# Moving the projected-row copy to ScalarE, early sign masks, and new homes for the scratch views in the two-layer attention kernel

A Trainium2 kernel in raw Bass, reviewed for correctness before it was run.

## The reference

~~~python
import numpy as np
import jax
import jax.numpy as jnp
def _softmax(x, axis=-1):
    return jax.nn.softmax(x, axis=axis)
def _gelu(x):
    return jax.nn.gelu(x, approximate=True)
def _silu(x):
    return jax.nn.silu(x)
def _sigmoid(x):
    return jax.nn.sigmoid(x)
def _layernorm(x, axis=-1, eps=1e-05):
    m = jnp.mean(x, axis=axis, keepdims=True)
    v = jnp.var(x, axis=axis, keepdims=True)
    return (x - m) / jnp.sqrt(v + eps)
def _scatter_add(tgt, idx, src, axis=0):
    return tgt.at[idx].add(src)
def _segment_sum(src, seg, n):
    return jax.ops.segment_sum(src, seg, n)
kernel_name = 'mk_adj_resnorm_d2_adj_r2_16d374'
def setup_inputs(seed: int=0):
    np.random.seed(seed)
    _w = jnp.asarray
    def _rec_inputs():
        import jax
        import jax.numpy as jnp
        _gk = jax.random.key(seed)
        x = -9.806e-05 + 1 * jax.random.normal(jax.random.fold_in(_gk, 1), (8192, 64), jnp.float32)
        _w = (1.0 + jnp.arange(8192, dtype=jnp.float32)) ** (-0.5)
        _w = _w / _w.mean()
        _pij = jnp.clip(0.000488281 * _w[:, None] * _w[None, :], 0.0, 1.0)
        _a = jax.random.uniform(jax.random.fold_in(_gk, 2), (8192, 8192)) < _pij
        adj = _a.astype(jnp.int32)
        return (x, adj)
    x, adj = _rec_inputs()
    def _L0_gnn_setup():
        import jax, jax.numpy as jnp
        import numpy as np
        ALPHA = 0.2
        MASK_VAL = -9000000000000000.0
        key = jax.random.key(seed)
        k1, k2, k3 = jax.random.split(key, 3)
        N, D = (4096, 64)
        h = jax.random.normal(k1, (N, D), dtype=jnp.float32)
        adj = jax.random.randint(k2, (N, N), 0, 2, dtype=jnp.int32)
        a = jax.random.normal(k3, (2 * D, 1), dtype=jnp.float32) * (1.414 / np.sqrt(D))
        return {'h': h, 'adj': adj, 'a': a}
    _L0_gnn_all = _L0_gnn_setup()
    _L0_gnn_in = {k: v for k, v in _L0_gnn_all.items() if k in ('a',)}
    del _L0_gnn_all
    def _L1_gnn_setup():
        import jax, jax.numpy as jnp
        import numpy as np
        N = 4096
        F_IN = 64
        F_OUT = 64
        NEG_SLOPE = 0.01
        MASK_FILL = -1000000000000.0
        key = jax.random.key(seed)
        k1, k2, k3, k4 = jax.random.split(key, 4)
        x = jax.random.normal(k1, (N, F_IN), dtype=jnp.float32)
        adj_matrix = jax.random.randint(k2, (N, N), 0, 2, dtype=jnp.int32)
        W = jax.random.normal(k3, (F_IN, F_OUT), dtype=jnp.float32) * (1.0 / np.sqrt(F_IN))
        a = jax.random.normal(k4, (2 * F_IN, 1), dtype=jnp.float32) * (1.0 / np.sqrt(2 * F_IN))
        return {'x': x, 'adj_matrix': adj_matrix, 'W': W, 'a': a}
    _L1_gnn_all = _L1_gnn_setup()
    _L1_gnn_in = {k: v for k, v in _L1_gnn_all.items() if k in ('W', 'a')}
    del _L1_gnn_all
    return {'x': x, 'adj': adj, 'L0_gnn_a': _L0_gnn_in['a'], 'L1_gnn_W': _L1_gnn_in['W'], 'L1_gnn_a': _L1_gnn_in['a']}
def reference(x, adj, L0_gnn_a, L1_gnn_W, L1_gnn_a):
    import jax
    import jax.numpy as jnp
    def _L0_gnn_ref(h, adj, a):
        import jax, jax.numpy as jnp
        import numpy as np
        ALPHA = 0.2
        MASK_VAL = -9000000000000000.0
        D = h.shape[1]
        wh1 = h @ a[:D, :]
        wh2 = h @ a[D:, :]
        e = wh1 + wh2.T
        e = jnp.where(e > 0, e, ALPHA * e)
        scores = jnp.where(adj > 0, e, MASK_VAL)
        attention = jax.nn.softmax(scores, axis=1)
        h_prime = attention @ h
        return jax.nn.relu(h_prime)
    def _L1_gnn_ref(x, adj_matrix, W, a):
        import jax, jax.numpy as jnp
        import numpy as np
        N = 4096
        F_IN = 64
        F_OUT = 64
        NEG_SLOPE = 0.01
        MASK_FILL = -1000000000000.0
        h = x @ W
        a1 = a[:F_OUT, 0]
        a2 = a[F_OUT:, 0]
        f1 = h @ a1
        f2 = h @ a2
        e = jax.nn.leaky_relu(f1[:, None] + f2[None, :], NEG_SLOPE)
        e = jnp.where(adj_matrix > 0, e, MASK_FILL)
        attention = jax.nn.softmax(e, axis=1)
        h_prime = attention @ h
        return jax.nn.elu(h_prime)
    x = _layernorm(x + _L0_gnn_ref(x, adj, L0_gnn_a), axis=-1)
    x = _layernorm(x + _L1_gnn_ref(x, adj, L1_gnn_W, L1_gnn_a), axis=-1)
    return x
_drawn_inputs = setup_inputs
def setup_inputs(seed=0):
    import zlib
    import numpy as np
    out = dict(_drawn_inputs(seed))
    spreads = {}
    factors = {}
    for name, (base, spread) in spreads.items():
        noise = np.random.default_rng([zlib.crc32(name.encode()), seed]).standard_normal(out[name].shape)
        drawn = base * np.exp(spread * noise) if base else spread * noise
        out[name] = jnp.asarray(drawn.astype(out[name].dtype))
    for name, factor in factors.items():
        out[name] = (out[name] * factor).astype(out[name].dtype)
    return out
~~~

## The kernel before

This version passed the check below.

~~~python
import numpy as np
import concourse.bass as bass
from concourse import mybir
from contextlib import ExitStack
FP32 = mybir.dt.float32
BF16 = mybir.dt.bfloat16
FP16 = mybir.dt.float16
INT16 = mybir.dt.int16
UINT16 = mybir.dt.uint16
INT32 = mybir.dt.int32
ALU = mybir.AluOpType
ACT = mybir.ActivationFunctionType
AX = mybir.AxisListType
P = 128
N = 8192
F = 64
FE = F + 1
BLOCKS = N // P
GROUPS = 8
GB = BLOCKS // GROUPS
GN = GB * P
JB = 4
BATCHES = BLOCKS // JB
UNROLL = 4
QUADS = BATCHES // UNROLL
CONSTS = 8 * 16
PARTS_PER_QUAD = GROUPS // QUADS
PARTS = 3
HALF = GB // 2
BANK = 512
HUGE = 2.0 ** 100
PLUS_BITS = 0x3C00
EPS = 1e-5
SLOPES = (0.2, 0.01)
ADJ_SLOTS, S1_SLOTS, S2_SLOTS = 4, 2, 4
SLOTS = (S1_SLOTS, S2_SLOTS)
LB = GROUPS * BATCHES
LAYER_FREES = 2 + 2 * GROUPS
SUM_AFTER = 0
ROOT_AFTER_XT = 5
ELU_AFTER, ROOT_AFTER = 6, 10
FREE = 1
FINISH_STEPS = (16, 17)
def build(nc, x_rows, x_cols, adj_t, a0_row, a0, a1, w, w_t, out):
    ctx = ExitStack()
    def sb(name, shape, dt=FP32):
        return ctx.enter_context(nc.sbuf_tensor(name, shape, dt))
    def sem(name):
        return ctx.enter_context(nc.semaphore(name))
    with ctx:
        x_sb = sb("x_sb", [P, BLOCKS, F])
        h_sb = sb("h_sb", [P, BLOCKS, FE])
        hs_sb = sb("hs_sb", [P, BLOCKS, 2, PARTS, FE], BF16)
        u_row = sb("u_row", [P, N])
        adj_sb = sb("adj_sb", [P, ADJ_SLOTS, JB, GN], BF16)
        sign_sb = sb("sign_sb", [P, S2_SLOTS, JB, GN], FP16)
        s1_sb = sb("s1_sb", [P, S1_SLOTS, JB, GN], BF16)
        s2_sb = sign_sb[:, :, :, :].bitcast(BF16)
        stage = sb("stage", [P, GB, 2, FE])
        stage_2 = sb("stage_2", [P, GB, 2, FE])
        num = stage_2[:, :, 0, :]
        tmp = stage_2[:, :, 1, :]
        xt_sb = s1_sb[:, :, :, :].rearrange("p k j i -> p (k j i)").bitcast(FP32)\
            .rearrange("p (c n) -> p c n", c=GROUPS)
        product = sign_sb[:, 2:4, :, :].rearrange("p k j i -> p (k j i)").bitcast(FP32)\
            .rearrange("p (b f) -> p b f", b=BLOCKS)
        hsum_group = sign_sb[:, 1, :, :].rearrange("p j i -> p (j i)").bitcast(FP32)[:, 0:GROUPS * FE]\
            .rearrange("p (c f) -> p c f", c=GROUPS)
        ident = sb("ident", [P, P])
        ones = sb("ones", [P, P])
        a_row = sb("a_row", [P, 2, F])
        a0_sb = sb("a0_sb", [P, 2])
        w_ext = sb("w_ext", [P, F + 2])
        a_wide = [sb("a0_wide", [P, P]), sb("a1_wide", [P, P])]
        a1_sb = sb("a1_sb", [F, 2])
        w_t_sb = sb("w_t_sb", [F, 2, F])
        uv = sb("uv", [P, BLOCKS, 2])
        v_huge = sb("v_huge", [P, BLOCKS])
        fac = sb("fac", [P, 4, BLOCKS])
        peak = sb("peak", [P, BLOCKS])
        vmax_part = sb("vmax_part", [P, 1])
        vmax_one = sb("vmax_one", [1, 1])
        vmax = sb("vmax", [P, 1])
        hsum_part = sb("hsum_part", [P, FE])
        hsum = sb("hsum", [P, FE])
        small = sb("small", [P, 6, GB])
        acc = ctx.enter_context(nc.psum_tensor("acc", [P, GB, BANK], FP32))
        consts_loaded = sem("consts_loaded")
        x_loaded = sem("x_loaded")
        xt_loaded = sem("xt_loaded")
        ident_made = sem("ident_made")
        adj_loaded = [sem(f"adj_loaded{i}") for i in range(ADJ_SLOTS)]
        w_projected = sem("w_projected")
        w_ready = sem("w_ready")
        xt_made = sem("xt_made")
        xt_copied = sem("xt_copied")
        u_made = sem("u_made")
        h_made = sem("h_made")
        v_ready = sem("v_ready")
        u_copied = sem("u_copied")
        h_copied = sem("h_copied")
        stat_in = sem("stat_in")
        stat_out = sem("stat_out")
        exp_in = sem("exp_in")
        exp_out = sem("exp_out")
        vector_step = sem("vector_step")
        parts_ready = sem("parts_ready")
        stage_filled = sem("stage_filled")
        part_made = sem("part_made")
        sign_ready = sem("sign_ready")
        adj_read = sem("adj_read")
        masks_ready = sem("masks_ready")
        masks_used = sem("masks_used")
        half_summed = sem("half_summed")
        first_copied = sem("first_copied")
        acc_free = sem("acc_free")
        mid_added = sem("mid_added")
        stage_read = sem("stage_read")
        elu_in = sem("elu_in")
        elu_out = sem("elu_out")
        norm_in = sem("norm_in")
        norm_ln = sem("norm_ln")
        norm_out = sem("norm_out")
        rows_ready = sem("rows_ready")
        out_sent = sem("out_sent")
        block = ctx.enter_context(nc.Block())
        def of_group(g):
            return bass.ds(g * GB, GB)
        sums = acc[:, :, 0:2 * PARTS * FE].rearrange("p b (s t f) -> p b s t f", s=2, t=PARTS)
        def u_banks(layer, c):
            first = 2 * (c % 4) if layer == 0 else 2 + 2 * (c % 2)
            return acc[:, first:first + 2, :]
        h_banks = acc[:, 6:8, :].rearrange("p r (m c) -> p r m c", m=HALF)
        @block.gpsimd
        def _(pool):
            pool.memset(ident[:, :], 0.0).then_inc(ident_made, 1)
            pool.wait_ge(ident_made, 1)
            pool.affine_select(out=ident[:, :], in_=ident[:, :], compare_op=ALU.not_equal, fill=1.0,
                               base=0, pattern=[[-1, P]], channel_multiplier=1).then_inc(ident_made, 1)
            def load(batch, k):
                pool.dma_start(adj_sb[:, k, :, :].rearrange("p j i -> p (j i)"),
                               adj_t[bass.ds(batch * P, P), :]).then_inc(adj_loaded[k], 16)
            pool.wait_ge(x_loaded, 16)
            pool.wait_ge(xt_loaded, 16)
            for layer in range(2):
                if layer == 0:
                    for k in range(ADJ_SLOTS):
                        load(k, k)
                with pool.Fori(1 - layer, LB // UNROLL) as q:
                    for k in range(UNROLL):
                        pool.wait_ge(adj_read, layer * LB + q * UNROLL + k + 1 - ADJ_SLOTS)
                        load(q * UNROLL + k, k)
        @block.sync
        def _(sp):
            for half in range(2):
                rows = slice(half * F, (half + 1) * F)
                sp.dma_start(a0_sb[rows, :], a0).then_inc(consts_loaded, 16)
                sp.dma_start(w_ext[rows, 0:F], w).then_inc(consts_loaded, 16)
                sp.dma_start(w_t_sb[:, half, :], w_t).then_inc(consts_loaded, 16)
            sp.dma_start(a1_sb[:, :], a1).then_inc(consts_loaded, 16)
            sp.dma_start(a_row[:, :, :].rearrange("p k f -> p (k f)"), a0_row.to_broadcast([P, 2 * F]))\
                .then_inc(consts_loaded, 16)
            sp.dma_start(x_sb[:, :, :], x_rows).then_inc(x_loaded, 16)
            with sp.Fori(0, GROUPS) as g:
                sp.wait_ge(rows_ready, FREE + GROUPS + g + 1)
                sp.dma_start(out[:, of_group(g), :], x_sb[:, of_group(g), :]).then_inc(out_sent, 16)
            sp.wait_ge(out_sent, 16 * GROUPS)
        @block.tensor
        def _(pe):
            pe.sem_inc(masks_used, S2_SLOTS)
            pe.wait_ge(consts_loaded, CONSTS)
            nc.tensor.matmul(acc[:, 7, 0:2], w_t_sb[:, :, :].rearrange("k r m -> k (r m)"), a1_sb[:, :],
                             start=True, stop=True).then_inc(w_projected, 1)
            pe.wait_ge(w_ready, 1)
            pe.wait_ge(ident_made, 2)
            def project_u(layer, c):
                for half in range(2):
                    rows = slice(half * F, (half + 1) * F)
                    ins = nc.tensor.matmul(u_banks(layer, c)[:, half, :], a_wide[layer][rows, :],
                                           xt_sb[rows, c, :], start=True, stop=True)
                ins.then_inc(u_made, 1)
            def transpose(c):
                pe.wait_ge(rows_ready, FREE + c + 1)
                for m in range(HALF):
                    ins = nc.tensor.transpose(
                        acc[:, c % 2, m * P:(m + 1) * P],
                        x_sb[:, c * GB + 2 * m:c * GB + 2 * m + 2, :].rearrange("p b f -> p (b f)"), ident[:, :])
                ins.then_inc(xt_made, 1)
            def project_h(c):
                for m in range(HALF):
                    for half in range(2):
                        rows = slice(half * F, (half + 1) * F)
                        ins = nc.tensor.matmul(h_banks[:, half, m, 0:F + 2], xt_sb[rows, c, m * P:(m + 1) * P],
                                               w_ext[rows, :], start=True, stop=True)
                ins.then_inc(h_made, 1)
            def prepare(layer):
                if layer == 0:
                    pe.wait_ge(xt_loaded, 16)
                    for c in range(GROUPS):
                        if c >= 4:
                            pe.wait_ge(u_copied, c - 3)
                        project_u(layer, c)
                else:
                    pe.wait_ge(acc_free, LAYER_FREES)
                    transpose(0)
                    transpose(1)
                    for c in range(GROUPS):
                        pe.wait_ge(xt_copied, c + 1)
                        if c >= 2:
                            pe.wait_ge(u_copied, GROUPS + c - 1)
                        project_u(layer, c)
                        if c >= 1:
                            pe.wait_ge(h_copied, 1 + c)
                        project_h(c)
                        if c + 2 < GROUPS:
                            transpose(c + 2)
                pe.wait_ge(stat_in, 2 * layer + 1)
                nc.tensor.transpose(acc[0:1, 0, 0:P], vmax_part[:, :], ident[:, :])
                nc.tensor.matmul(acc[:, 1, 0:FE], ones[:, :], hsum_part[:, :], start=True, stop=True)\
                    .then_inc(stat_out, 1)
                pe.wait_ge(stat_in, 2 * layer + 2)
                nc.tensor.matmul(acc[:, 0, P:P + 1], ones[0:1, :], vmax_one[:, :], start=True, stop=True)\
                    .then_inc(stat_out, 1)
            def quad(layer, g, q, first=False, last=False):
                for k in range(UNROLL):
                    batch = q * UNROLL + k
                    if k % 2 == 0:
                        pe.wait_ge(parts_ready, FREE + layer * GROUPS + PARTS_PER_QUAD * q + k // 2 + 1)
                    pe.wait_ge(masks_ready, layer * LB + g * BATCHES + batch + 1)
                    for b in range(GB):
                        if first and k == 0 and b % HALF == 0:
                            pe.wait_ge(acc_free, layer * LAYER_FREES + 2 * g + 1 + b // HALF)
                        for j in range(JB):
                            for s, mask in enumerate((s1_sb, s2_sb)):
                                ins = nc.tensor.matmul(
                                    acc[:, b, s * PARTS * FE:(s + 1) * PARTS * FE],
                                    mask[:, k % SLOTS[s], j, b * P:(b + 1) * P],
                                    hs_sb[:, bass.ds(batch * JB + j, 1), s, :, :].rearrange(
                                        "p o t f -> p (o t f)"),
                                    start=first and k == 0 and j == 0 and s == 0,
                                    stop=last and k == UNROLL - 1 and j == JB - 1 and s == 1,
                                    skip_group_check=True)
                        if last and k == UNROLL - 1 and b == HALF - 1:
                            ins.then_inc(half_summed, 1)
                    ins.then_inc(masks_used, 1)
            for layer in range(2):
                prepare(layer)
                with pe.Fori(0, GROUPS) as g:
                    quad(layer, g, 0, first=True)
                    with pe.Fori(1, QUADS - 1) as q:
                        quad(layer, g, q)
                    quad(layer, g, QUADS - 1, last=True)
        @block.scalar
        def _(act):
            def sign(layer, g, batch):
                k = batch % S2_SLOTS
                act.wait_ge(masks_used, layer * LB + g * BATCHES + batch + 1)
                first_target = (g + batch) * GN - batch * GN
                for j in range(JB):
                    ins = nc.scalar.activation(sign_sb[:, k, j, :], u_row[:, bass.ds(first_target, GN)], ACT.Sign,
                                               bias=v_huge[:, bass.ds(batch * JB + j, 1)])
                ins.then_inc(sign_ready, 1)
            def round_parts(layer, pair, part):
                for k, buffer in enumerate((stage, stage_2)):
                    act.wait_ge(stage_filled, 2 * PARTS * (layer * GROUPS // 2 + pair) + 2 * part + k + 1)
                    nc.scalar.copy(hs_sb[:, of_group(2 * pair + k), :, part, :], buffer[:, :, :, :])\
                        .then_inc(part_made if part < PARTS - 1 else parts_ready, 1)
            def copy_first(layer, g):
                done = layer * GROUPS + g
                act.wait_ge(stage_read, FREE + done)
                for half in range(2):
                    if half == 0:
                        act.wait_ge(half_summed, done + 1)
                    else:
                        act.wait_ge(masks_used, S2_SLOTS + layer * LB + (g + 1) * BATCHES)
                    banks = slice(half * HALF, (half + 1) * HALF)
                    nc.scalar.copy(stage[:, banks, :, :], sums[:, banks, :, 0, :]).then_inc(first_copied, 1)
            def elu_exp(g):
                act.wait_ge(elu_in, g + 1)
                nc.scalar.activation(num[:, :, 0:F], num[:, :, 0:F], ACT.Exp).then_inc(elu_out, 1)
            def norm_root(layer, g):
                done = layer * GROUPS + g
                act.wait_ge(norm_in, done + 1)
                nc.scalar.activation(small[:, 3, :], small[:, 2, :], ACT.Ln).then_inc(norm_ln, 1)
                act.wait_ge(norm_ln, done + 1)
                nc.scalar.activation(small[:, 3, :], small[:, 3, :], ACT.Exp, scale=-0.5).then_inc(norm_out, 1)
            for layer in range(2):
                if layer == 0:
                    act.dma_start(xt_sb, x_cols).then_inc(xt_loaded, 16)
                    act.wait_ge(x_loaded, 16)
                    nc.scalar.copy(h_sb[:, :, 0:F], x_sb[:, :, :]).then_inc(h_copied, 1)
                else:
                    for c in range(GROUPS):
                        act.wait_ge(xt_made, c + 1)
                        nc.scalar.copy(xt_sb[:, c, :], acc[:, c % 2, :]).then_inc(xt_copied, 1)
                        if c == ROOT_AFTER_XT:
                            norm_root(0, GROUPS - 1)
                act.wait_ge(u_copied, (layer + 1) * GROUPS)
                act.wait_ge(v_ready, layer + 1)
                sign(layer, 0, 0)
                act.wait_ge(exp_in, layer + 1)
                nc.scalar.activation(fac[:, :, :], fac[:, :, :], ACT.Exp).then_inc(exp_out, 1)
                for part in range(PARTS):
                    round_parts(layer, 0, part)
                for batch in range(BATCHES):
                    q, k = divmod(batch, UNROLL)
                    if batch > 0:
                        sign(layer, 0, batch)
                    if q < QUADS - 1 and k > 0:
                        round_parts(layer, q + 1, k - 1)
                with act.Fori(1, GROUPS) as g:
                    for batch in range(BATCHES):
                        sign(layer, g, batch)
                        if batch == SUM_AFTER + 1:
                            copy_first(layer, g - 1)
                        if batch == ELU_AFTER and layer == 1:
                            elu_exp(g - 1)
                        if batch == ROOT_AFTER:
                            norm_root(layer, g - 1)
                copy_first(layer, GROUPS - 1)
                if layer == 1:
                    elu_exp(GROUPS - 1)
                    norm_root(layer, GROUPS - 1)
        @block.vector
        def _(dve):
            count = [0]
            def link(ins, base=None):
                count[0] += 1
                ins.then_inc(vector_step, 1)
                dve.wait_ge(vector_step, count[0] if base is None else base + count[0])
            def wide(ap, n, dim=2):
                shape = [P, GB, n]
                return ap.unsqueeze(dim).to_broadcast(shape)
            tt, ts, stt = nc.vector.tensor_tensor, nc.vector.tensor_scalar, nc.vector.scalar_tensor_tensor
            for free in (stage_read, parts_ready, rows_ready):
                dve.sem_inc(free, FREE)
            nc.vector.memset(h_sb[:, :, F:FE], 1.0)
            nc.vector.memset(ones[:, :], 1.0)
            dve.wait_ge(consts_loaded, CONSTS)
            ts(a_wide[0][:, :], a0_sb[:, 0:1].to_broadcast([P, P]), HUGE, None, ALU.mult)
            dve.wait_ge(w_projected, 1)
            link(nc.vector.tensor_copy(w_ext[:, F:F + 2], acc[:, 7, 0:2]))
            ts(a_wide[1][:, :], w_ext[:, F:F + 1].to_broadcast([P, P]), HUGE, None, ALU.mult).then_inc(w_ready, 1)
            def keep_u(layer, c):
                dve.wait_ge(u_made, layer * GROUPS + c + 1)
                ts(u_row[:, c * GN:(c + 1) * GN].bitcast(INT32).rearrange("p (m r n) -> p r m n", m=HALF, r=2),
                   u_banks(layer, c).bitcast(INT32).rearrange("p r (m n) -> p r m n", m=HALF), -2, None,
                   ALU.bitwise_and).then_inc(u_copied, 1)
            def keep_h(c):
                blocks = of_group(c)
                dve.wait_ge(h_made, c + 1)
                nc.vector.tensor_copy(uv[:, blocks, :].rearrange("p (m r) c -> p r m c", r=2),
                                      h_banks[:, :, :, F:F + 2])
                nc.vector.tensor_copy(h_sb[:, blocks, 0:F].rearrange("p (m r) c -> p r m c", r=2),
                                      h_banks[:, :, :, 0:F]).then_inc(h_copied, 1)
            def sum_h(c):
                nc.vector.reduce_sum(hsum_group[:, c, :], h_sb[:, of_group(c), :].rearrange("p b f -> p f b"), AX.X)
            def multiply_a(k):
                link(tt(product, x_sb[:, :, :], a_row[:, k, :].unsqueeze(1).to_broadcast([P, BLOCKS, F]), ALU.mult))
            def prepare(layer):
                if layer == 0:
                    dve.wait_ge(x_loaded, 16)
                    multiply_a(0)
                    link(nc.vector.reduce_sum(uv[:, :, 0], product, AX.X))
                    keep_u(0, 0)
                    multiply_a(1)
                    keep_u(0, 1)
                    link(nc.vector.reduce_sum(uv[:, :, 1], product, AX.X))
                    keep_u(0, 2)
                    dve.wait_ge(h_copied, 1)
                    for c in range(GROUPS):
                        sum_h(c)
                        if c + 3 < GROUPS:
                            keep_u(0, c + 3)
                else:
                    finish = {0: scale, 1: mean_if_alone, 2: divide, 3: centre, 4: variance, 5: normalise}
                    for c in range(GROUPS):
                        if c in finish:
                            finish[c](0, GROUPS - 1, 0)
                        keep_u(1, c)
                        keep_h(c)
                        dve.wait_ge(h_copied, 1 + c + 1)
                        sum_h(c)
                link(ts(v_huge[:, :], uv[:, :, 1], HUGE, 2.0 ** -30, ALU.mult, ALU.add))
                v_bits = v_huge[:, :].bitcast(INT32)
                ts(v_bits, v_bits, 1, None, ALU.bitwise_or).then_inc(v_ready, 1)
                nc.vector.reduce_max(vmax_part[:, :], uv[:, :, 1], AX.X)
                nc.vector.reduce_sum(hsum_part[:, :], hsum_group[:, :, :].rearrange("p c f -> p f c"), AX.X)\
                    .then_inc(stat_in, 1)
                dve.wait_ge(stat_out, 2 * layer + 1)
                nc.vector.tensor_copy(hsum[:, :], acc[:, 1, 0:FE])
                nc.vector.reduce_max(vmax_one[:, :], acc[0:1, 0, 0:P], AX.X).then_inc(stat_in, 1)
                dve.wait_ge(stat_out, 2 * layer + 2)
                nc.vector.tensor_copy(vmax[:, :], acc[:, 0, P:P + 1]).then_inc(acc_free, 2)
                dve.wait_ge(acc_free, layer * LAYER_FREES + 2)
                ts(fac[:, 0, :], uv[:, :, 0], vmax[:, :], None, ALU.add)
                ts(fac[:, 1, :], uv[:, :, 0], vmax[:, :], SLOPES[layer], ALU.add, ALU.mult)
                ts(fac[:, 2, :], uv[:, :, 1], vmax[:, :], None, ALU.subtract)
                link(ts(fac[:, 3, :], uv[:, :, 1], vmax[:, :], SLOPES[layer], ALU.subtract, ALU.mult))
                link(tt(peak[:, :], fac[:, 0, :], fac[:, 1, :], ALU.max))
                tt(fac[:, 0, :], fac[:, 0, :], peak[:, :], ALU.subtract)
                tt(fac[:, 1, :], fac[:, 1, :], peak[:, :], ALU.subtract).then_inc(exp_in, 1)
                dve.wait_ge(exp_out, layer + 1)
            def multiply(layer, pair):
                for k, buffer in enumerate((stage, stage_2)):
                    blocks = of_group(2 * pair + k)
                    dve.wait_ge(parts_ready, FREE + layer * GROUPS + max(2 * pair + k - 1, 0))
                    tt(buffer[:, :, 0, :], h_sb[:, blocks, :], wide(fac[:, 2, blocks], FE), ALU.mult)
                    tt(buffer[:, :, 1, :], h_sb[:, blocks, :], wide(fac[:, 3, blocks], FE), ALU.mult)\
                        .then_inc(stage_filled, 1)
            def take_away(layer, pair, part):
                for k, buffer in enumerate((stage, stage_2)):
                    rounded = hs_sb[:, of_group(2 * pair + k), :, part, :]
                    dve.wait_ge(part_made, 2 * (PARTS - 1) * (layer * GROUPS // 2 + pair) + 2 * part + k + 1)
                    tt(buffer[:, :, :, :], buffer[:, :, :, :], rounded, ALU.subtract).then_inc(stage_filled, 1)
            def classify(layer, g, batch):
                t, k = layer * LB + g * BATCHES + batch, batch % ADJ_SLOTS
                adj = adj_sb[:, k, :, :].bitcast(INT16)
                kind = sign_sb[:, k, :, :].bitcast(INT16)
                dve.wait_ge(adj_loaded[k], 16 * (layer * LB // UNROLL + g * QUADS + batch // UNROLL + 1))
                dve.wait_ge(sign_ready, t + 1)
                tt(kind, adj, sign_sb[:, k, :, :].bitcast(UINT16), ALU.min).then_inc(adj_read, 1)
            def compare(layer, g, batch):
                t, k = layer * LB + g * BATCHES + batch, batch % S2_SLOTS
                kind = sign_sb[:, k, :, :].bitcast(INT16)
                dve.wait_ge(adj_read, t + 1)
                dve.wait_ge(masks_used, t + 1 + S2_SLOTS - S1_SLOTS)
                ts(s1_sb[:, batch % S1_SLOTS, :, :], kind, float(PLUS_BITS), None, ALU.is_equal)
                ts(s2_sb[:, k, :, :], kind, float(PLUS_BITS), None, ALU.is_gt).then_inc(masks_ready, 1)
            def add_parts(layer, g):
                for half in range(2):
                    banks = slice(half * HALF, (half + 1) * HALF)
                    dve.wait_ge(first_copied, 2 * (layer * GROUPS + g) + half + 1)
                    step = layer * GROUPS * 2 + 2 * g + half
                    tt(stage[:, banks, :, :], stage[:, banks, :, :], sums[:, banks, :, 1, :], ALU.add)\
                        .then_inc(mid_added, 1)
                    dve.wait_ge(mid_added, step + 1)
                    tt(stage[:, banks, :, :], stage[:, banks, :, :], sums[:, banks, :, 2, :], ALU.add)\
                        .then_inc(acc_free, 1)
            y, o = num[:, :, 0:F], tmp[:, :, 0:F]
            def scale(layer, g, base):
                rows = of_group(g)
                dve.wait_ge(acc_free, layer * LAYER_FREES + 2 + 2 * (g + 1))
                dve.wait_ge(rows_ready, FREE + layer * GROUPS + g)
                tt(num, stage[:, :, 0, :], wide(fac[:, 0, rows], FE), ALU.mult)
                link(tt(tmp, stage[:, :, 1, :], wide(fac[:, 1, rows], FE), ALU.mult), base)
                tt(num, num, tmp, ALU.add).then_inc(stage_read, 1)
            def mean_if_alone(layer, g, base):
                dve.wait_ge(stage_read, FREE + layer * GROUPS + g + 1)
                link(ts(small[:, 0, :], num[:, :, F], 0.0, None, ALU.is_equal), base)
                link(tt(tmp, wide(hsum[:, :], FE, 1), wide(small[:, 0, :], FE), ALU.mult), base)
                link(tt(num, num, tmp, ALU.add), base)
            def divide(layer, g, base):
                link(nc.vector.reciprocal(small[:, 1, :], num[:, :, F]), base)
                link(tt(o, num[:, :, 0:F], wide(small[:, 1, :], F), ALU.mult), base)
                if layer == 0:
                    link(stt(y, o, 0.0, x_sb[:, of_group(g), :], ALU.max, ALU.add), base)
                else:
                    ts(y, o, 0.0, None, ALU.min).then_inc(elu_in, 1)
            def elu(layer, g, base):
                if layer == 1:
                    dve.wait_ge(elu_out, g + 1)
                    link(stt(y, o, 0.0, y, ALU.max, ALU.add), base)
                    link(stt(y, y, -1.0, x_sb[:, of_group(g), :], ALU.add, ALU.add), base)
            def centre(layer, g, base):
                link(nc.vector.reduce_sum(small[:, 0, :], y, AX.X), base)
                link(ts(small[:, 1, :], small[:, 0, :], 1.0 / F, None, ALU.mult), base)
                link(tt(y, y, wide(small[:, 1, :], F), ALU.subtract), base)
            def variance(layer, g, base):
                link(tt(o, y, y, ALU.mult), base)
                link(nc.vector.reduce_sum(small[:, 0, :], o, AX.X), base)
                ts(small[:, 2, :], small[:, 0, :], 1.0 / F, EPS, ALU.mult, ALU.add).then_inc(norm_in, 1)
            def normalise(layer, g, base):
                root, t = small[:, 3, :], small[:, 4, :]
                dve.wait_ge(norm_out, layer * GROUPS + g + 1)
                link(tt(t, root, root, ALU.mult), base)
                link(tt(t, t, small[:, 2, :], ALU.mult), base)
                link(ts(t, t, -0.5, 1.5, ALU.mult, ALU.add), base)
                link(tt(small[:, 5, :], root, t, ALU.mult), base)
                tt(x_sb[:, of_group(g), :], num[:, :, 0:F], wide(small[:, 5, :], F), ALU.mult)\
                    .then_inc(rows_ready, 1)
            for layer in range(2):
                if layer == 1:
                    dve.wait_ge(masks_used, S2_SLOTS + LB)
                    dve.wait_ge(sign_ready, LB)
                prepare(layer)
                multiply(layer, 0)
                classify(layer, 0, 0)
                take_away(layer, 0, 0)
                compare(layer, 0, 0)
                take_away(layer, 0, 1)
                for batch in range(BATCHES):
                    q, k = divmod(batch, UNROLL)
                    if batch > 0:
                        classify(layer, 0, batch)
                        compare(layer, 0, batch)
                    if q < QUADS - 1 and k == 0:
                        multiply(layer, q + 1)
                    elif q < QUADS - 1 and k < PARTS:
                        take_away(layer, q + 1, k - 1)
                pieces = {1: scale, 2: mean_if_alone, 4: divide, 7: elu, 8: centre, 9: variance, 12: normalise}
                start, steps = count[0], FINISH_STEPS[layer]
                with dve.Fori(1, GROUPS) as g:
                    base = (g - 1) * steps
                    for batch in range(BATCHES):
                        classify(layer, g, batch)
                        if batch == SUM_AFTER + 1:
                            add_parts(layer, g - 1)
                        compare(layer, g, batch)
                        if batch in pieces:
                            pieces[batch](layer, g - 1, base)
                assert count[0] - start == steps
                count[0] = start + (GROUPS - 1) * steps
                add_parts(layer, GROUPS - 1)
                if layer == 1:
                    for piece in pieces.values():
                        piece(layer, GROUPS - 1, 0)
    return nc
def kernel(x, adj, L0_gnn_a, L1_gnn_W, L1_gnn_a):
    import concourse.bacc as bacc
    from concourse.bass_utils import run_bass_kernel_spmd
    x, adj, a0, w, a1 = (np.asarray(v) for v in (x, adj, L0_gnn_a, L1_gnn_W, L1_gnn_a))
    adj_t = adj.reshape(GROUPS, GN, BATCHES, JB, P).transpose(0, 2, 4, 3, 1)
    arrays = {
        "x_rows": x.reshape(BLOCKS, P, F).transpose(1, 0, 2),
        "x_cols": x.reshape(GROUPS, HALF, 2, P, F).transpose(2, 4, 0, 1, 3).reshape(2 * F, GROUPS, HALF * P),
        "adj_t": adj_t.reshape(GROUPS * BATCHES * P, JB * GN),
        "a0_row": a0.T,
        "a0": a0.reshape(2, F).T,
        "a1": a1.reshape(2, F).T,
        "w": w,
        "w_t": w.T,
    }
    arrays = {name: np.ascontiguousarray(v) for name, v in arrays.items()}
    nc = bacc.Bacc("TRN2", target_bir_lowering=False, num_devices=1)
    args = [nc.dram_tensor(name, v.shape, mybir.dt.from_np(v.dtype), kind="ExternalInput").ap()
            for name, v in arrays.items()]
    out = nc.dram_tensor("out", (P, BLOCKS, F), FP32, kind="ExternalOutput").ap()
    build(nc, *args, out)
    result = run_bass_kernel_spmd(nc, [arrays], core_ids=[0]).results[0]["out"]
    return result.transpose(1, 0, 2).reshape(N, F)
~~~

## The change

The change shortens the preparation phase of each layer. ScalarE now evacuates the projected row `u` from PSUM, and VectorE clears its low bits later, in place and in two bulk operations. The scratch views `xt_sb`, `product` and `hsum_group` move from the mask buffers into the not-yet-filled `hs_flat`. Sign masks can therefore be made while preparation is still running: batch 0 in layer 0, and four batches in layer 1.

~~~diff
--- before.py
+++ after.py
@@ -36,8 +36,9 @@
 SLOTS = (S1_SLOTS, S2_SLOTS)
 LB = GROUPS * BATCHES
 LAYER_FREES = 2 + 2 * GROUPS
 SUM_AFTER = 0
+EARLY = 4
 ROOT_AFTER_XT = 5
 ELU_AFTER, ROOT_AFTER = 6, 10
 FREE = 1
 FINISH_STEPS = (16, 17)
@@ -49,9 +50,10 @@
         return ctx.enter_context(nc.semaphore(name))
     with ctx:
         x_sb = sb("x_sb", [P, BLOCKS, F])
         h_sb = sb("h_sb", [P, BLOCKS, FE])
-        hs_sb = sb("hs_sb", [P, BLOCKS, 2, PARTS, FE], BF16)
+        hs_flat = sb("hs_flat", [P, BLOCKS * 2 * PARTS * FE], BF16)
+        hs_sb = hs_flat[:, :].rearrange("p (b s t f) -> p b s t f", b=BLOCKS, s=2, t=PARTS)
         u_row = sb("u_row", [P, N])
         adj_sb = sb("adj_sb", [P, ADJ_SLOTS, JB, GN], BF16)
         sign_sb = sb("sign_sb", [P, S2_SLOTS, JB, GN], FP16)
         s1_sb = sb("s1_sb", [P, S1_SLOTS, JB, GN], BF16)
@@ -59,14 +61,12 @@
         stage = sb("stage", [P, GB, 2, FE])
         stage_2 = sb("stage_2", [P, GB, 2, FE])
         num = stage_2[:, :, 0, :]
         tmp = stage_2[:, :, 1, :]
-        xt_sb = s1_sb[:, :, :, :].rearrange("p k j i -> p (k j i)").bitcast(FP32)\
-            .rearrange("p (c n) -> p c n", c=GROUPS)
-        product = sign_sb[:, 2:4, :, :].rearrange("p k j i -> p (k j i)").bitcast(FP32)\
-            .rearrange("p (b f) -> p b f", b=BLOCKS)
-        hsum_group = sign_sb[:, 1, :, :].rearrange("p j i -> p (j i)").bitcast(FP32)[:, 0:GROUPS * FE]\
-            .rearrange("p (c f) -> p c f", c=GROUPS)
+        words = hs_flat[:, :].bitcast(FP32)
+        xt_sb = words[:, 0:N // 2].rearrange("p (c n) -> p c n", c=GROUPS)
+        product = words[:, N // 2:N].rearrange("p (b f) -> p b f", b=BLOCKS)
+        hsum_group = words[:, N:N + GROUPS * FE].rearrange("p (c f) -> p c f", c=GROUPS)
         ident = sb("ident", [P, P])
         ones = sb("ones", [P, P])
         a_row = sb("a_row", [P, 2, F])
         a0_sb = sb("a0_sb", [P, 2])
@@ -96,8 +96,9 @@
         xt_copied = sem("xt_copied")
         u_made = sem("u_made")
         h_made = sem("h_made")
         v_ready = sem("v_ready")
+        u_cleared = sem("u_cleared")
         u_copied = sem("u_copied")
         h_copied = sem("h_copied")
         stat_in = sem("stat_in")
         stat_out = sem("stat_out")
@@ -251,16 +252,23 @@
                         quad(layer, g, q)
                     quad(layer, g, QUADS - 1, last=True)
         @block.scalar
         def _(act):
+            def sign_block(layer, g, batch, j):
+                ins = nc.scalar.activation(
+                    sign_sb[:, batch % S2_SLOTS, j, :],
+                    u_row[:, bass.ds((g + batch) * GN - batch * GN, GN)], ACT.Sign,
+                    bias=v_huge[:, batch * JB + j:batch * JB + j + 1])
+                if j == JB - 1:
+                    ins.then_inc(sign_ready, 1)
             def sign(layer, g, batch):
-                k = batch % S2_SLOTS
                 act.wait_ge(masks_used, layer * LB + g * BATCHES + batch + 1)
-                first_target = (g + batch) * GN - batch * GN
                 for j in range(JB):
-                    ins = nc.scalar.activation(sign_sb[:, k, j, :], u_row[:, bass.ds(first_target, GN)], ACT.Sign,
-                                               bias=v_huge[:, bass.ds(batch * JB + j, 1)])
-                ins.then_inc(sign_ready, 1)
+                    sign_block(layer, g, batch, j)
+            def keep_u(layer, c):
+                act.wait_ge(u_made, layer * GROUPS + c + 1)
+                nc.scalar.copy(u_row[:, c * GN:(c + 1) * GN].rearrange("p (m r n) -> p r m n", m=HALF, r=2),
+                               u_banks(layer, c).rearrange("p r (m n) -> p r m n", m=HALF)).then_inc(u_copied, 1)
             def round_parts(layer, pair, part):
                 for k, buffer in enumerate((stage, stage_2)):
                     act.wait_ge(stage_filled, 2 * PARTS * (layer * GROUPS // 2 + pair) + 2 * part + k + 1)
                     nc.scalar.copy(hs_sb[:, of_group(2 * pair + k), :, part, :], buffer[:, :, :, :])\
@@ -289,26 +297,44 @@
                     act.dma_start(xt_sb, x_cols).then_inc(xt_loaded, 16)
                     act.wait_ge(x_loaded, 16)
                     nc.scalar.copy(h_sb[:, :, 0:F], x_sb[:, :, :]).then_inc(h_copied, 1)
                 else:
-                    for c in range(GROUPS):
-                        act.wait_ge(xt_made, c + 1)
-                        nc.scalar.copy(xt_sb[:, c, :], acc[:, c % 2, :]).then_inc(xt_copied, 1)
+                    early = [(batch, j) for batch in range(EARLY) for j in range(JB)]
+                    act.wait_ge(sign_ready, LB)
+                    for c in range(GROUPS + 1):
+                        if c < GROUPS:
+                            act.wait_ge(xt_made, c + 1)
+                            nc.scalar.copy(xt_sb[:, c, :], acc[:, c % 2, :]).then_inc(xt_copied, 1)
+                        if c >= 1:
+                            keep_u(1, c - 1)
                         if c == ROOT_AFTER_XT:
                             norm_root(0, GROUPS - 1)
-                act.wait_ge(u_copied, (layer + 1) * GROUPS)
-                act.wait_ge(v_ready, layer + 1)
-                sign(layer, 0, 0)
+                        if c == 3:
+                            act.wait_ge(v_ready, 3)
+                            act.wait_ge(u_cleared, 3)
+                            act.wait_ge(masks_used, LB + S2_SLOTS)
+                        if c >= 3:
+                            for batch, j in early[:3]:
+                                sign_block(1, 0, batch, j)
+                            early = early[3:]
+                if layer == 0:
+                    for c in range(GROUPS):
+                        keep_u(0, c)
+                        if c == 3:
+                            act.wait_ge(v_ready, 2)
+                            act.wait_ge(u_cleared, 1)
+                            sign(0, 0, 0)
                 act.wait_ge(exp_in, layer + 1)
                 nc.scalar.activation(fac[:, :, :], fac[:, :, :], ACT.Exp).then_inc(exp_out, 1)
                 for part in range(PARTS):
                     round_parts(layer, 0, part)
                 for batch in range(BATCHES):
                     q, k = divmod(batch, UNROLL)
-                    if batch > 0:
+                    if batch >= (1 if layer == 0 else EARLY):
                         sign(layer, 0, batch)
                     if q < QUADS - 1 and k > 0:
                         round_parts(layer, q + 1, k - 1)
+                act.wait_ge(u_cleared, 2 * layer + 2)
                 with act.Fori(1, GROUPS) as g:
                     for batch in range(BATCHES):
                         sign(layer, g, batch)
                         if batch == SUM_AFTER + 1:
@@ -340,13 +366,16 @@
             ts(a_wide[0][:, :], a0_sb[:, 0:1].to_broadcast([P, P]), HUGE, None, ALU.mult)
             dve.wait_ge(w_projected, 1)
             link(nc.vector.tensor_copy(w_ext[:, F:F + 2], acc[:, 7, 0:2]))
             ts(a_wide[1][:, :], w_ext[:, F:F + 1].to_broadcast([P, P]), HUGE, None, ALU.mult).then_inc(w_ready, 1)
-            def keep_u(layer, c):
-                dve.wait_ge(u_made, layer * GROUPS + c + 1)
-                ts(u_row[:, c * GN:(c + 1) * GN].bitcast(INT32).rearrange("p (m r n) -> p r m n", m=HALF, r=2),
-                   u_banks(layer, c).bitcast(INT32).rearrange("p r (m n) -> p r m n", m=HALF), -2, None,
-                   ALU.bitwise_and).then_inc(u_copied, 1)
+            def clear_u(layer, first, last):
+                dve.wait_ge(u_copied, layer * GROUPS + last)
+                bits = u_row[:, first * GN:last * GN].bitcast(INT32)
+                ts(bits, bits, -2, None, ALU.bitwise_and).then_inc(u_cleared, 1)
+            def lift_v(blocks):
+                link(ts(v_huge[:, blocks], uv[:, blocks, 1], HUGE, 2.0 ** -30, ALU.mult, ALU.add))
+                v_bits = v_huge[:, blocks].bitcast(INT32)
+                ts(v_bits, v_bits, 1, None, ALU.bitwise_or).then_inc(v_ready, 1)
             def keep_h(c):
                 blocks = of_group(c)
                 dve.wait_ge(h_made, c + 1)
                 nc.vector.tensor_copy(uv[:, blocks, :].rearrange("p (m r) c -> p r m c", r=2),
@@ -359,35 +388,37 @@
                 link(tt(product, x_sb[:, :, :], a_row[:, k, :].unsqueeze(1).to_broadcast([P, BLOCKS, F]), ALU.mult))
             def prepare(layer):
                 if layer == 0:
                     dve.wait_ge(x_loaded, 16)
-                    multiply_a(0)
-                    link(nc.vector.reduce_sum(uv[:, :, 0], product, AX.X))
-                    keep_u(0, 0)
-                    multiply_a(1)
-                    keep_u(0, 1)
-                    link(nc.vector.reduce_sum(uv[:, :, 1], product, AX.X))
-                    keep_u(0, 2)
+                    for k in (1, 0):
+                        multiply_a(k)
+                        link(nc.vector.reduce_sum(uv[:, :, k], product, AX.X))
+                        if k == 1:
+                            lift_v(slice(0, 2 * GB))
+                            lift_v(slice(2 * GB, BLOCKS))
+                            clear_u(0, 0, 1)
                     dve.wait_ge(h_copied, 1)
                     for c in range(GROUPS):
                         sum_h(c)
-                        if c + 3 < GROUPS:
-                            keep_u(0, c + 3)
                 else:
                     finish = {0: scale, 1: mean_if_alone, 2: divide, 3: centre, 4: variance, 5: normalise}
                     for c in range(GROUPS):
                         if c in finish:
                             finish[c](0, GROUPS - 1, 0)
-                        keep_u(1, c)
                         keep_h(c)
                         dve.wait_ge(h_copied, 1 + c + 1)
                         sum_h(c)
-                link(ts(v_huge[:, :], uv[:, :, 1], HUGE, 2.0 ** -30, ALU.mult, ALU.add))
-                v_bits = v_huge[:, :].bitcast(INT32)
-                ts(v_bits, v_bits, 1, None, ALU.bitwise_or).then_inc(v_ready, 1)
+                        if c == 1:
+                            lift_v(slice(0, 2 * GB))
+                            clear_u(1, 0, 1)
+                        if c == 6:
+                            classify(1, 0, 0)
+                    lift_v(slice(2 * GB, BLOCKS))
                 nc.vector.reduce_max(vmax_part[:, :], uv[:, :, 1], AX.X)
                 nc.vector.reduce_sum(hsum_part[:, :], hsum_group[:, :, :].rearrange("p c f -> p f c"), AX.X)\
                     .then_inc(stat_in, 1)
+                if layer == 0:
+                    classify(0, 0, 0)
                 dve.wait_ge(stat_out, 2 * layer + 1)
                 nc.vector.tensor_copy(hsum[:, :], acc[:, 1, 0:FE])
                 nc.vector.reduce_max(vmax_one[:, :], acc[0:1, 0, 0:P], AX.X).then_inc(stat_in, 1)
                 dve.wait_ge(stat_out, 2 * layer + 2)
@@ -484,11 +515,10 @@
                     dve.wait_ge(masks_used, S2_SLOTS + LB)
                     dve.wait_ge(sign_ready, LB)
                 prepare(layer)
                 multiply(layer, 0)
-                classify(layer, 0, 0)
+                compare(layer, 0, 0)
                 take_away(layer, 0, 0)
-                compare(layer, 0, 0)
                 take_away(layer, 0, 1)
                 for batch in range(BATCHES):
                     q, k = divmod(batch, UNROLL)
                     if batch > 0:
@@ -497,8 +527,10 @@
                     if q < QUADS - 1 and k == 0:
                         multiply(layer, q + 1)
                     elif q < QUADS - 1 and k < PARTS:
                         take_away(layer, q + 1, k - 1)
+                    if batch == BATCHES - 3:
+                        clear_u(layer, 1, GROUPS)
                 pieces = {1: scale, 2: mean_if_alone, 4: divide, 7: elu, 8: centre, 9: variance, 12: normalise}
                 start, steps = count[0], FINISH_STEPS[layer]
                 with dve.Fori(1, GROUPS) as g:
                     base = (g - 1) * steps
~~~

## The check

The check is the build for the chip, then a run in the instruction-level simulator with its race detector on. The run must end, and the outputs must be finite and agree with the reference within bounds. The ways it can end:

A. it passes
B. a data race: two accesses to the same memory (SBUF, PSUM or DRAM) that nothing orders, a PSUM bank conflict among them
C. a semaphore race: a wait that different increments can meet, or an increment or clear that is not ordered with a wait and can change what the wait sees
D. deadlock or hang: instructions wait on each other for ever, whether the build finds the cycle, the simulator stops, or the run times out
E. NaN or inf turns up in an output or on the way
F. wrong values: finite, but they differ from the reference by more than the check allows
G. a read of memory that was never written or still holds another tile's data, or an access out of bounds
H. the build refuses the kernel: no space, an operand or instruction that the hardware rules do not allow, or a check of the builder such as low-precision accumulation
I. the chip stops the program with an error

## The review, before the run

**Scratch views in `hs_flat`.** The buffer holds 64·2·3·65 = 24960 bf16, which is 12480 words. The views end at 4096, 8192 and 8712 words, so they fit and are disjoint.
- Layer 0: `round_parts` overwrites `xt_sb` only after ACT has waited for all eight `u_made`. `stage_filled` orders the DVE scratch before it.
- Layer 1: the ACT copy into `xt_sb` waits `xt_made`, which PE raises after its last layer-0 matmul. `sum_h` runs after `masks_used >= S2_SLOTS + LB`. `round_parts` comes after `h_made` 8, through `stage_filled`. Safe.

**`u_row`.** `u_cleared` reaches 1, 2, 3, 4 for the four `clear_u` calls.
- ACT waits 1 before the first sign and 2 before the layer-0 loop. It waits 3 before the early signs and 4 before the layer-1 loop.
- Layer-1 `keep_u` rewrites the row after `act.wait_ge(sign_ready, LB)`. Safe.

**`v_huge`.** The early signs use 4·4 = 16 blocks, exactly `slice(0, 2 * GB)`, behind `v_ready` 3. Later blocks are covered by `exp_in`, which a later DVE instruction raises. Safe.

**Mask slots.** The early signs fill four slots after `masks_used >= 132`, and batch 4 waits for 133. From c=3 to c=8 there are six visits of up to three blocks, enough for all 16. `classify(1, 0, 0)` needs `sign_ready` 129, which ACT raises at c=4. No cycle found.

**Layer-1 PSUM.** `u_banks(1, c)` uses banks 2–5, statistics use 0–1 and `h_banks` uses 6–7. PE has waited for `xt_copied` 8 before the statistics. The `keep_u(1, 6)` and `keep_u(1, 7)` reads precede `parts_ready`, which PE awaits before its first quad. Safe.

**Layer-0 PSUM: least trust.** `u_banks(0, c)` starts at bank `2 * (c % 4)`, so c=4 puts its result in banks 0 and 1.
- PE's strongest wait in the projection loop is `pe.wait_ge(u_copied, c - 3)` at c=7, that is `u_copied >= 4`. This proves only that chunks 0–3 have been read.
- PE then waits `stat_in >= 1`. It writes `acc[0:1, 0, 0:P]` by transpose and `acc[:, 1, 0:FE]` by matmul.
- Before the change, DVE ran every `keep_u` itself before raising `stat_in`, so `stat_in` also proved that banks 0 and 1 had been read.
- ACT now does that read, in `keep_u(0, 4)`, after `sign(0, 0, 0)`. On the way to `stat_in`, of the semaphores that ACT raises, DVE waits for only `u_copied >= 1` (in `clear_u(0, 0, 1)`) and `h_copied >= 1`. Neither covers chunk 4.
- The moved `classify(0, 0, 0)` does not help. It comes after `stat_in`, and its `sign_ready` 1 is raised before `keep_u(0, 4)`.

PE's writes to banks 0 and 1 are therefore unordered with ACT's read of the same bytes. DVE's `tensor_copy(hsum...)` read of bank 1 is unordered with that ACT read too. The Trainium skill's "PSUM — Partial Sum Buffer" says different engines must be kept apart per bank and quadrant, two reads included.

In the usual timing ACT probably finishes first. DVE has four passes of 4096 elements plus eight group sums before `stat_in`, so the values may come out right. A detector that follows semaphores would still report the pair. A PE wait for `u_copied >= GROUPS` before the layer-0 statistics would order the PE writes and, through `stat_out`, the DVE reads.

**Shapes and numerics.** The ACT copy uses matching [P, 2, 4, 128] views. An fp32 copy keeps the bits, so clearing bit 0 afterwards gives the same row. `hs_sb` is now an access pattern, but its slices have the same strides. The link count inside the loops is unchanged. SBUF use is unchanged.

Chances: A 14%, B 77%, C 2%, D 2%, E 1%, F 1%, G 1%, H 2%, I 0%.

Forecast: B

## The result

The version failed with a data race.

~~~text
RaceCondition: Single-core race (core 0)
READ(hs_flat) without proper synchronization with prior op WRITE(hs_flat) which is DVE instruction #15, but this READ is only synchronized with DVE instructions through #14.
Prior Instruction I-3486 : DVE TensorReduce wait:S[h_copied]>=1 out=[dt.float32@hs_flat_set+8192:[[12480, 128], [1, 65]]] in=[dt.float32@h_sb_set:[[4160, 128], [1, 65], [65, 8]]] op=AluOpType.add axis=AxisListType.X 
Current Instruction I-3495 : DVE TensorReduce out=[dt.float32@hsum_part_set:[[65, 128], [1, 65]]] in=[dt.float32@hs_flat_set+8192:[[12480, 128], [1, 65], [65, 8]]] op=AluOpType.add axis=AxisListType.X  update:S[stat_in]++1
~~~

## The repair

A later version passed the same check. Against the failing version:

~~~diff
--- before.py
+++ after.py
@@ -215,6 +215,7 @@
                         project_h(c)
                         if c + 2 < GROUPS:
                             transpose(c + 2)
+                pe.wait_ge(u_copied, (layer + 1) * GROUPS)
                 pe.wait_ge(stat_in, 2 * layer + 1)
                 nc.tensor.transpose(acc[0:1, 0, 0:P], vmax_part[:, :], ident[:, :])
                 nc.tensor.matmul(acc[:, 1, 0:FE], ones[:, :], hsum_part[:, :], start=True, stop=True)\
@@ -383,7 +384,8 @@
                 nc.vector.tensor_copy(h_sb[:, blocks, 0:F].rearrange("p (m r) c -> p r m c", r=2),
                                       h_banks[:, :, :, 0:F]).then_inc(h_copied, 1)
             def sum_h(c):
-                nc.vector.reduce_sum(hsum_group[:, c, :], h_sb[:, of_group(c), :].rearrange("p b f -> p f b"), AX.X)
+                link(nc.vector.reduce_sum(hsum_group[:, c, :],
+                                          h_sb[:, of_group(c), :].rearrange("p b f -> p f b"), AX.X))
             def multiply_a(k):
                 link(tt(product, x_sb[:, :, :], a_row[:, k, :].unsqueeze(1).to_broadcast([P, BLOCKS, F]), ALU.mult))
             def prepare(layer):
~~~

## Which parts matter

Each of these was run through the same check:

- only the part of the repair at lines 218 to 218 (from `pe.wait_ge(stat_in, 2 * layer + 1)`) of the failing version: failed with a data race, as before
- only the part of the repair at lines 386 to 386 (from `nc.vector.reduce_sum(hsum_group[:, c, :], h_sb[:, of_group(c), :].rear`) of the failing version: failed with a data race ("PsumBankConflict: PSUM bank conflict (core 0): PE WRITE(acc) and the earlier Activation READ(acc) both use PSUM bank 0, partitions 0-31, and nothing orders them: the earlier instruction is Activation instruction #11 and engine PE is only synchronized with Activation instructions through #6. Two engines may not access one 2048-byte PSUM bank within the same 32-partition quadrant at the same time, reads included and whether or not their bytes overlap (here partitions 0-127 on Activation and 0-0 on PE): the bank is one single-ported RAM per partition and th")

## Why

**The reported race.** In layer 0 the new `prepare` runs `sum_h(c)` for eight groups. Each call writes one slice of `hsum_group`. Then `reduce_max` fills `vmax_part`, and `reduce_sum(hsum_part[:, :], hsum_group...)` reads all eight slices. No wait stands between those writes and that read.

Counting DVE instructions from the start of its block:
- 1–2: the two memsets.
- 3: the `a_wide[0]` product.
- 4: the linked `w_ext` copy.
- 5: the `a_wide[1]` product.
- 6–7: `multiply_a(1)` and its reduction.
- 8–11: two calls of `lift_v`.
- 12: `clear_u(0, 0, 1)`.
- 13–14: `multiply_a(0)` and its linked reduction.
- 15–22: `sum_h(0)` to `sum_h(7)`.
- 23: `reduce_max`.
- 24: the reported read.

The last `link` before the read is number 14, so the tool says "only synchronized with DVE instructions through #14". Number 15 is `sum_h(0)`: its output starts at word 8192, the start of `hsum_group`, and it carries `wait:S[h_copied]>=1`. The layer-1 sums wait for at least 2.

Before the change, `link(ts(v_huge[:, :], ...))` stood between the sums and the read. That link existed for `v_huge`, but waiting for its completion also covered the earlier sums. In layer 0, `lift_v` now runs before the sums, so the cover went with it. Layer 1 still has it, because `lift_v(slice(2 * GB, BLOCKS))` follows its loop. Moving the view to `hs_flat` is not the cause; the same order of instructions would race in the old location.

**The second race.** With only the `link` repair, the check reports PE writing `acc` bank 0, partitions 0-0, against an ACT read. Counting ACT instructions with the DMA start as 1, the `h_sb` copy is 2, `keep_u(0, 0)` to `keep_u(0, 3)` are 3–6, the four sign blocks are 7–10, and `keep_u(0, 4)` is 11. These match the message's #11 and "through #6". PE's wait `u_copied >= 4` at c=7 covers chunks 0–3 only. The write is the `vmax_part` transpose, and `keep_u(0, 4)` reads banks 0 and 1.

**The repair.**
- `link(...)` in `sum_h` puts a wait on `vector_step` after each sum, ahead of the read. This is real ordering.
- `pe.wait_ge(u_copied, (layer + 1) * GROUPS)` makes PE wait until ACT has read all chunks. This also is real ordering.

The part runs decide that both are needed. The PE wait alone failed with the data race as before, and the `link` alone failed on the PSUM conflict. Together they pass.

Parts of the repair look surplus. By code order, the layer-1 `link`s repeat the cover of the last `lift_v`, and in layer 0 one `link` on `sum_h(7)` should do. The layer-1 PE wait guards banks 2–5, which the statistics do not touch. None of these reductions was run.

The early signs, `classify` and `clear_u` show no fault of their own in these runs. The runs do not settle whether DVE's `hsum` read of bank 1 would have been reported separately.

## On a chip

The skill page "VectorE: DVE Perf Modes" says pipeline drain does not make a same-engine read after write safe, but it also reports that one intervening DVE op removed the stale reads it measured. Here `reduce_max` stands between the last sum and the read, so harm on a chip from the reported pair is possible in principle but not shown. For the second race, "PSUM — Partial Sum Buffer" says overlapping accesses to one bank and quadrant raise an error and can return wrong data, but nothing shown says the two would overlap in time.

## The review in hindsight

The letter was right, and the race the review named is real: the run with only the `link` repair reports exactly the bank 0 conflict between PE and `keep_u(0, 4)`. It was not the first failure.

The review passed over the reported pair in its scratch section. "`stage_filled` orders the DVE scratch before it" checked only the later overwrite by ACT. It did not ask whether DVE's own write and read of `hsum_group` were ordered. "The link count inside the loops is unchanged" checked the arithmetic of the counter, not which accesses each `link` had been covering.

The diff shows the gap. It deletes `link(ts(v_huge[:, :], ...))` from between the sums and `reduce_sum(hsum_part...)`, and in layer 0 it puts the replacement ahead of `sum_h`. Asking which earlier DVE writes that deleted link also ordered would have led to `sum_h`, which has no `link` of its own.

The step that led to the second race was sound. It asked what `stat_in` had proved while DVE ran `keep_u`, and what it proved once ACT did. The same question, put to the moved `link`, finds the first race.

## What to carry to other kernels

When an instruction with a completion wait is moved or deleted, list every earlier write on that engine that the wait also covered, not only the value it was written for. On VectorE, program order alone does not order a write and a later read of the same bytes; a wait that proves the write has completed, or an explicit drain, must lie between them. When work moves to another engine, recompute what each semaphore of the old engine still proves to third engines, PSUM banks included. One race found does not end the search: here two independent ones needed two separate repairs.
